# A change to a kernel

A Trainium2 kernel in Tile for eight cores. Each change is traced through the code before it is run; then its result is given, and at the end why.

## The inputs

From the reference program:

~~~python
kernel_name = 'mk_adj_resnorm_d2_adj_r2_2b12ed'
_drawn_inputs = setup_float32
def setup_float32(seed: int=0):
    np.random.seed(seed)
    _w = jnp.asarray
    def _rec_inputs():
        import jax
        import jax.numpy as jnp
        _gk = jax.random.key(0)
        x = -0.000929 + 1 * jax.random.normal(jax.random.fold_in(_gk, 1), (2048, 128), jnp.float32)
        _w = (1.0 + jnp.arange(2048, dtype=jnp.float32)) ** (-0.5)
        _w = _w / _w.mean()
        _pij = jnp.clip(0.000976562 * _w[:, None] * _w[None, :], 0.0, 1.0)
        _a = jax.random.uniform(jax.random.fold_in(_gk, 2), (2048, 2048)) < _pij
        _a = jnp.logical_or(_a, jnp.eye(2048, dtype=bool))
        _af = _a.astype(jnp.float32)
        _af = _af * jax.random.uniform(jax.random.fold_in(_gk, 3), (2048, 2048), jnp.float32, 0.05, 1)
        adj = _af
        return (x, adj)
    x, adj = _rec_inputs()
    def _L0_gnn_setup():
        import jax, jax.numpy as jnp
        import numpy as np
        N = 4096
        D = 128
        key = jax.random.key(0)
        kx, ka, kw1, kw2 = jax.random.split(key, 4)
        x = jax.random.normal(kx, (N, D), dtype=jnp.float32)
        A = jax.random.uniform(ka, (N, N), dtype=jnp.float32)
        s = 0.05
        W1 = jax.random.normal(kw1, (D, D), dtype=jnp.float32) * s
        b1 = jnp.zeros((D,), dtype=jnp.float32)
        W2 = jax.random.normal(kw2, (D, D), dtype=jnp.float32) * s
        b2 = jnp.zeros((D,), dtype=jnp.float32)
        return {'x': x, 'A': A, 'W1': W1, 'b1': b1, 'W2': W2, 'b2': b2}
    _L0_gnn_all = _L0_gnn_setup()
    _L0_gnn_in = {k: v for k, v in _L0_gnn_all.items() if k in ('W1', 'b1', 'W2', 'b2')}
    del _L0_gnn_all
    def _L1_gnn_setup():
        import jax, jax.numpy as jnp
        import numpy as np
        N = 4096
        F_IN = 128
        FILTERS = 128
        EDGE_PROB = 0.004
        key = jax.random.key(0)
        k_x, k_a, k_w1, k_w2, k_w3 = jax.random.split(key, 5)
        x = jax.random.normal(k_x, (N, F_IN), dtype=jnp.float32)
        A = (jax.random.uniform(k_a, (N, N)) < EDGE_PROB).astype(jnp.float32)
        scale = 1.0 / np.sqrt(F_IN)
        W1 = jax.random.normal(k_w1, (F_IN, FILTERS), dtype=jnp.float32) * scale
        W2 = jax.random.normal(k_w2, (F_IN, FILTERS), dtype=jnp.float32) * scale
        W3 = jax.random.normal(k_w3, (F_IN, FILTERS), dtype=jnp.float32) * scale
        return {'x': x, 'A': A, 'W1': W1, 'W2': W2, 'W3': W3}
    _L1_gnn_all = _L1_gnn_setup()
    _L1_gnn_in = {k: v for k, v in _L1_gnn_all.items() if k in ('W1', 'W2', 'W3')}
    del _L1_gnn_all
    return {'x': x, 'adj': adj, 'L0_gnn_W1': _L0_gnn_in['W1'], 'L0_gnn_b1': _L0_gnn_in['b1'], 'L0_gnn_W2': _L0_gnn_in['W2'], 'L0_gnn_b2': _L0_gnn_in['b2'], 'L1_gnn_W1': _L1_gnn_in['W1'], 'L1_gnn_W2': _L1_gnn_in['W2'], 'L1_gnn_W3': _L1_gnn_in['W3']}
def setup_float32(seed=0):
    import zlib
    import numpy as np
    out = dict(_drawn_inputs(seed))
    spreads = {'L0_gnn_b1': (0.0, 0.1), 'L0_gnn_b2': (0.0, 0.1)}
    factors = {}
    for name, (base, spread) in spreads.items():
        noise = np.random.default_rng([zlib.crc32(name.encode()), seed]).standard_normal(out[name].shape)
        drawn = base * np.exp(spread * noise) if base else spread * noise
        out[name] = jnp.asarray(drawn.astype(out[name].dtype))
    for name, factor in factors.items():
        out[name] = (out[name] * factor).astype(out[name].dtype)
    return out
def setup_inputs():
    return {k: jnp.asarray(v).astype(jnp.bfloat16) for k, v in setup_float32(0).items()}
~~~

## The kernel

This version passes the check below.

~~~python
import concourse.bass as bass
from concourse import mybir
from concourse.masks import make_identity
BF = mybir.dt.bfloat16
F32 = mybir.dt.float32
ACT = mybir.ActivationFunctionType
ALU = mybir.AluOpType
ENG = mybir.EngineType
GROUPS = [list(range(8))]
P = 128
F = 128
H = 64
def input_shard_spec():
    return {"adj": ("core_a", None)}
def kernel(tc, ins, outs):
    nc = tc.nc
    x, adj, out = ins["x"], ins["adj"], outs[0]
    a_src = adj[:, :].rearrange("(t p q) j -> t p q j", t=2, q=4)
    x_src = x[:, :].rearrange("(s t p q) f -> t p s q f", s=2, t=2, q=4)
    o_dst = out[:, :].rearrange("(s t p q) f -> t p s q f", s=2, t=2, q=4)
    with (
        tc.sbuf_pool(name="const", bufs=1) as cp,
        tc.sbuf_pool(name="work", bufs=1) as wp,
        tc.psum_pool(name="ptr", bufs=2) as ptr,
        tc.psum_pool(name="pmm", bufs=1) as pmm,
    ):
        every = {}
        mine = {}
        for t in range(2):
            for n in ("h", "o"):
                every[n, t] = wp.tile([P, 8, F], BF, name=f"ev_{n}{t}")
                mine[n, t] = wp.tile([P, F], BF, name=f"mi_{n}{t}")
            for n in ("u", "t", "v"):
                for h in range(2):
                    every[n, t, h] = wp.tile([P, 8, H], BF, name=f"ev_{n}{t}{h}")
                    mine[n, t, h] = wp.tile([P, H], BF, name=f"mi_{n}{t}{h}")
        with tc.manual_schedule(engines={ENG.PE, ENG.DVE, ENG.Activation, ENG.SP, ENG.Pool}):
            sem, comm = {}, {}
            blocks = []
            def leave():
                blocks.pop().__exit__(None, None, None)
            def enter(stream, *keys):
                if blocks:
                    leave()
                shared = [every[k][:] for k in keys]
                blocks.append(tc.collective(replica_groups=GROUPS, shared_outs=shared, sems=len(keys), stream=stream))
                comm["cur"] = cc = blocks[-1].__enter__()
                for k, one in zip(keys, cc.sems):
                    sem[k], comm[k] = one, cc
            def wait_entry():
                comm["cur"].wait_entry_barrier(synchronizes=[])
            def quarters(n):
                return [(n, t, h) for h in range(2) for t in range(2)]
            enter(0, ("h", 0), ("h", 1), *quarters("u"))
            junk = cp.tile([P, 512], BF, name="junk")
            nc.vector.memset(junk[:], 0.0)
            eps_y = cp.tile([P, 1], F32, name="eps_y")
            nc.vector.memset(eps_y[:], 1e-5)
            jact = cp.tile([P, 1], F32, name="jact")
            bank_no = [0]
            def bank(i, name, cols=F):
                bank_no[0] += 1
                return pmm.tile([P, cols], F32, name=f"{name}_{bank_no[0]}", tag=f"bank{i}")
            def warm(n, cols=128, i=5):
                jps = bank(i, "jps", cols)
                for _ in range(n):
                    nc.tensor.matmul(jps[:], junk[:, :P], junk[:, :cols], start=True, stop=True)
            xs = [cp.tile([P, 8, F], BF, name=f"xs{c}") for c in range(2)]
            anat = {(t, c): cp.tile([P, 1024], BF, name=f"anat{t}{c}") for t in range(2) for c in range(2)}
            w = {n: cp.tile([F, F], BF, name=f"w{n}") for n in (1, 2)}
            e0 = cp.tile([P, P], BF, name="e0")
            nc.vector.memset(e0[:], 0.0)
            nc.vector.memset(e0[0:1, :], 1.0)
            brow = {n: cp.tile([P, F], BF, name=f"brow{n}") for n in (1, 2)}
            for n in (1, 2):
                nc.vector.memset(brow[n][:], 0.0)
            wl = cp.tile([P, 3, F], BF, name="wl")
            xown = cp.tile([P, 2, F], BF, name="xown")
            nc.scalar.dma_start(out=xs[0][:].rearrange("p (s q) f -> p s q f", s=2), in_=x_src[0])
            nc.scalar.dma_start(out=w[1][:], in_=ins["L0_gnn_W1"][:, :])
            nc.scalar.activation(jact[:], eps_y[:], ACT.Abs_reciprocal_sqrt)
            pid = nc.sync.partition_id()
            q = bass.ds(pid & 3, 1)
            def load_a(t, c, lo=0, hi=2):
                src = a_src[t, :, q, :].squeeze(1).rearrange("p (s c j) -> p c s j", s=2, c=2)[:, c, lo:hi, :]
                dst = anat[t, c][:].rearrange("p (s j) -> p s j", s=2)[:, lo:hi, :]
                nc.sync.dma_start(out=dst, in_=src)
            load_a(0, 0, 0, 1)
            load_a(0, 0, 1, 2)
            load_a(0, 1)
            load_a(1, 0, 0, 1)
            nc.sync.dma_start(out=xs[1][:].rearrange("p (s q) f -> p s q f", s=2), in_=x_src[1])
            load_a(1, 0, 1, 2)
            load_a(1, 1, 0, 1)
            load_a(1, 1, 1, 2)
            nc.sync.dma_start(out=w[2][:], in_=ins["L0_gnn_W2"][:, :])
            for i in range(3):
                nc.sync.dma_start(out=wl[:, i, :], in_=ins[f"L1_gnn_W{3 - i}"][:, :])
            ident = cp.tile([P, P], BF, name="ident")
            make_identity(nc, ident[:])
            for n in (1, 2):
                nc.gpsimd.dma_start(out=brow[n][0:1, :], in_=ins[f"L0_gnn_b{n}"][:].unsqueeze(0))
            own = bass.ds(nc.gpsimd.partition_id(), 1)
            for t in range(2):
                nc.gpsimd.tensor_copy(xown[:, t, :], xs[t][:, own, :].squeeze(1))
            wc = cp.tile([P, 4, F], BF, name="wc")
            cmat = wc[:, 0, :]
            nc.vector.tensor_scalar_add(cmat, ident[:], -1.0 / F)
            ident3 = cp.tile([P, P], BF, name="ident3")
            nc.vector.tensor_scalar_mul(ident3[:], ident[:], 3.0)
            warm(7, 512)
            at = {(t, c): cp.tile([P, 8, P], BF, name=f"at{t}{c}") for t in range(2) for c in range(2)}
            turn = [0]
            def transposes(t, c, lo, hi, eng):
                i = turn[0] % 4
                turn[0] += 1
                pool, tag = (ptr, "pt") if i % 2 == 0 else (pmm, f"bank{4 + i // 2}")
                pt = pool.tile([P, hi - lo, P], BF, name=f"pt{turn[0]}", tag=tag)
                for r in range(lo, hi):
                    blk = anat[t, c][:].rearrange("p (s j q) -> p s q j", s=2, q=4)[:, r // 4, r % 4, :]
                    nc.tensor.transpose(pt[:, r - lo, :], blk, ident[:])
                dst = at[t, c][:, lo:hi, :]
                (nc.vector.tensor_copy if eng == "v" else nc.scalar.copy)(dst, pt[:])
            acc = {}
            def part(v, t, c, lo=0, hi=8, started=False):
                for r in range(lo, hi):
                    nc.tensor.matmul(acc[t][:], v[:, r, :], at[t, c][:, r, :], start=not started and c == 0 and r == 0, stop=c == 1 and r == 7)
            def to_sb(eng, src, name):
                d = wp.tile([P, F], BF, name=name)
                (nc.vector.tensor_copy if eng == "v" else nc.scalar.copy)(d[:], src)
                return d
            def send(*key, src=None):
                src = mine[key][:] if src is None else src
                cc = comm[key]
                inc = cc.remote_dma_broadcast_einops(every[key][:], src, remote_sem=sem[key], repeat="R p f -> S p R f")
                cc.wait_inc(sem[key], inc, acquire=[every[key][:]])
            def bias(dst, n):
                nc.tensor.matmul(dst, brow[n][:], e0[:, :dst.shape[-1]], start=True, stop=False)
            def relu(eng, src, name):
                d = wp.tile([P, P], BF, name=name)
                if eng == "v":
                    nc.vector.tensor_scalar_max(d[:], src, 0.0)
                else:
                    nc.scalar.activation(d[:], src, ACT.Relu)
                return d
            for t in range(2):
                acc[t] = bank(t, "acc")
            transposes(0, 0, 0, 4, "v")
            transposes(0, 0, 4, 8, "a")
            hp0 = bank(2, "hp")
            bias(hp0[:], 1)
            part(xs[0], 0, 0, 0, 4)
            transposes(0, 1, 0, 4, "v")
            transposes(0, 1, 4, 6, "v")
            transposes(0, 1, 6, 8, "a")
            part(xs[0], 0, 0, 4, 8)
            transposes(1, 0, 0, 4, "v")
            part(xs[1], 0, 1)
            transposes(1, 0, 4, 6, "v")
            transposes(1, 0, 6, 8, "a")
            ax0 = to_sb("v", acc[0][:], "ax0")
            def three(lhs, i, out):
                ps = bank(i, "wps", 3 * F)
                for j in range(3):
                    nc.tensor.matmul(ps[:, j * F:(j + 1) * F], lhs[:, j, :], cmat, start=True, stop=True)
                nc.scalar.copy(out, ps[:].rearrange("p (j f) -> p j f", j=3))
            cwT = cp.tile([P, 3, F], BF, name="cwT")
            xT = cp.tile([P, 2, P], BF, name="xT")
            part(xs[0], 1, 0, 0, 4)
            transposes(1, 1, 0, 2, "v")
            transposes(1, 1, 2, 4, "a")
            part(xs[0], 1, 0, 4, 6)
            transposes(1, 1, 4, 6, "v")
            nc.tensor.matmul(hp0[:], w[1][:], ax0[:], start=False, stop=True)
            hT0 = relu("a", hp0[:], "hT0")
            transposes(1, 1, 6, 8, "v")
            hp1 = [bank(0, "hp", H), bank(3, "hp", H)]
            for h in range(2):
                bias(hp1[h][:], 1)
            part(xs[0], 1, 0, 6, 8)
            part(xs[1], 1, 1, 0, 6)
            gp0 = bank(2, "gp")
            nc.tensor.matmul(gp0[:], hT0[:], w[2][:], start=True, stop=True)
            nc.scalar.copy(mine["h", 0][:], gp0[:])
            send("h", 0)
            part(xs[1], 1, 1, 6, 8)
            ax1 = to_sb("v", acc[1][:], "ax1")
            three(wl, 4, cwT[:])
            hT1 = wp.tile([P, P], BF, name="hT1")
            for h in range(2):
                nc.tensor.matmul(hp1[h][:], w[1][:], ax1[:, h * H:(h + 1) * H], start=False, stop=True)
            nc.vector.tensor_scalar_max(hT1[:, :H], hp1[0][:], 0.0)
            nc.scalar.activation(hT1[:, H:], hp1[1][:], ACT.Relu)
            gp1 = [bank(1, "gp", H), bank(2, "gp", H)]
            for h in range(2):
                nc.tensor.matmul(gp1[h][:], hT1[:], w[2][:, h * H:(h + 1) * H], start=True, stop=True)
            nc.vector.tensor_copy(mine["h", 1][:, :H], gp1[0][:])
            nc.scalar.copy(mine["h", 1][:, H:], gp1[1][:])
            send("h", 1)
            three(cwT, 5, wc[:, 1:4, :])
            pt = ptr.tile([P, 2, P], BF, name="ptx", tag="pt")
            for t in range(2):
                nc.tensor.transpose(pt[:, t, :], xown[:, t, :], ident[:])
            nc.vector.tensor_copy(xT[:], pt[:])
            for t in range(2):
                acc[t] = bank(t, "acc")
            cen = {t: ptr.tile([P, F], F32, name=f"cen{t}", tag="pt") for t in range(2)}
            up = {t: bank(4 + t, "up") for t in range(2)}
            sp = {t: bank(2 + t, "sp", 2 * F) for t in range(2)}
            def project(dst, lhs, lo, hi, first):
                nc.tensor.matmul(dst[:], lhs, wc[:, lo:hi, :], start=first, stop=not first)
            for t in range(2):
                bias(acc[t][:], 2)
            for t in range(2):
                part(every["h", 0], t, 0, started=True)
            project(cen[0], xT[:, 0, :], 0, 1, True)
            part(every["h", 1], 0, 1)
            rT0 = relu("v", acc[0][:], "rT0")
            part(every["h", 1], 1, 1)
            rT1 = relu("v", acc[1][:], "rT1")
            project(cen[0], rT0[:], 0, 1, False)
            project(cen[1], xT[:, 1, :], 0, 1, True)
            project(up[0], xT[:, 0, :], 1, 2, True)
            project(up[0], rT0[:], 1, 2, False)
            project(up[1], xT[:, 1, :], 1, 2, True)
            project(cen[1], rT1[:], 0, 1, False)
            project(up[1], rT1[:], 1, 2, False)
            for t, rT in ((0, rT0), (1, rT1)):
                project(sp[t], xT[:, t, :], 2, 4, True)
                project(sp[t], rT[:], 2, 4, False)
            warm(14, i=1)
            y = {t: wp.tile([P, F], BF, name=f"y{t}") for t in range(2)}
            side = {t: wp.tile([P, 2, F], F32, name=f"side{t}") for t in range(2)}
            sq = wp.tile([P, F], F32, name="sq")
            ss = {}
            def col(name):
                return wp.tile([P, 1], F32, name=name)
            def squares(name, src):
                a = col(f"ss{name}")
                nc.scalar.activation(sq[:, :src.shape[-1]], src, ACT.Square, accum_out=a[:])
                return a
            def rsqrt(name, a, eps):
                rs = col(f"rs{name}")
                nc.scalar.activation(rs[:], a[:], ACT.Abs_reciprocal_sqrt, scale=1.0 / F, bias=eps[:])
                return rs
            enter(1, *quarters("t"))
            wait_entry()
            rs = {}
            for t in range(2):
                rs[t] = rsqrt(f"y{t}", squares(f"y{t}", cen[t][:]), eps_y)
            for h in range(2):
                for t in range(2):
                    nc.vector.tensor_scalar_mul(mine["u", t, h][:], up[t][:, h * H:(h + 1) * H], rs[t][:])
                    send("u", t, h)
            enter(2, *quarters("v"))
            for t in range(2):
                nc.scalar.mul(y[t][:], cen[t][:], rs[t][:])
            for t in range(2):
                nc.vector.tensor_scalar_mul(side[t][:], sp[t][:].rearrange("p (j f) -> p j f", j=2), rs[t][:])
            zp = {(t, 0): bank(4 + t, "zp", H) for t in range(2)}
            for t in range(2):
                zp[t, 1] = ptr.tile([P, H], F32, name=f"zp{t}", tag="pt")
            def rows(out_ap, src, t, c, h, start, stop):
                for r in range(8):
                    nc.tensor.matmul(out_ap, at[t, c][:, r, :], every[src, c, h][:, r, :], start=start and r == 0, stop=stop and r == 7)
            def step(src, dst, j, order, after):
                ps = {}
                for h, t, c in order:
                    first = (h, t) not in ps
                    if first:
                        ps[h, t] = bank(2 * h + t, "st", H)
                    rows(ps[h, t][:], src, t, c, h, first, not first)
                    if not first:
                        nc.vector.tensor_tensor(mine[dst, t, h][:], ps[h, t][:], side[t][:, j, h * H:(h + 1) * H], op=ALU.add)
                        send(dst, t, h)
                        after.get((t, h), lambda: None)()
            step("u", "t", 0, ((0, 0, 0), (0, 1, 0), (0, 0, 1), (0, 1, 1), (1, 0, 0), (1, 0, 1), (1, 1, 0), (1, 1, 1)),
                 {(0, 1): wait_entry, (1, 1): lambda: enter(3, ("o", 0), ("o", 1))})
            def residual(h):
                for t in range(2):
                    nc.tensor.matmul(zp[t, h][:], ident3[:], y[t][:, h * H:(h + 1) * H], start=True, stop=False)
            residual(0)
            step("t", "v", 1, ((0, 0, 0), (0, 1, 0), (0, 1, 1), (0, 0, 1), (1, 1, 0), (1, 1, 1), (1, 0, 1), (1, 0, 0)),
                 {(0, 0): wait_entry})
            residual(1)
            eps_z, seen = {}, set()
            for h, t, c in ((0, 1, 1), (0, 0, 1), (0, 0, 0), (0, 1, 0), (1, 1, 1), (1, 1, 0), (1, 0, 1), (1, 0, 0)):
                last = (h, t) in seen
                seen.add((h, t))
                rows(zp[t, h][:], "v", t, c, h, False, last)
                if last and h == 0:
                    a = squares(f"zh{t}", zp[t, 0][:])
                    eps_z[t] = col(f"epsz{t}")
                    nc.vector.tensor_scalar(eps_z[t][:], a[:], 1.0 / F, 9e-5, op0=ALU.mult, op1=ALU.add)
                if last and h == 1:
                    rz = rsqrt(f"z{t}", squares(f"z{t}", zp[t, 1][:]), eps_z[t])
                    nc.vector.tensor_scalar_mul(mine["o", t][:, :H], zp[t, 0][:], rz[:])
                    nc.scalar.mul(mine["o", t][:, H:], zp[t, 1][:], rz[:])
                    send("o", t)
            leave()
            for t in (1, 0):
                nc.sync.dma_start(out=o_dst[t], in_=every["o", t][:].rearrange("p (s q) f -> p s q f", s=2))
~~~

## The check

Each version is built for the chip and then run in the instruction-level simulator with its race detector on. The run must end, and the outputs must be finite and agree with the reference within bounds. A version can fail by a data race, a semaphore race, a deadlock, NaN or inf, wrong values, a read of memory that it has not written, or a refusal by the build. The simulator fills memory that was never written with NaN and refuses most reads of bytes that still belong to an earlier tile. Tile gives a tile its slot at its first write; tiles of one tag take their slots in the order in which the code first writes them, while other ready work may be reordered; a deadlock over slots is found when the kernel is built.

## Change 1, to the kernel above

~~~diff
--- before.py
+++ after.py
@@ -11,13 +11,13 @@
 F = 128
 H = 64
 def input_shard_spec():
-    return {"adj": ("core_a", None)}
+    return {"adj": (("core_a", "core_b", "hbm"), None)}
 def kernel(tc, ins, outs):
     nc = tc.nc
     x, adj, out = ins["x"], ins["adj"], outs[0]
-    a_src = adj[:, :].rearrange("(t p q) j -> t p q j", t=2, q=4)
-    x_src = x[:, :].rearrange("(s t p q) f -> t p s q f", s=2, t=2, q=4)
-    o_dst = out[:, :].rearrange("(s t p q) f -> t p s q f", s=2, t=2, q=4)
+    a_src = adj[:, :].rearrange("(p t) j -> t p j", t=2)
+    x_src = x[:, :].rearrange("(r p t) f -> p r (t f)", r=8, t=2)
+    o_dst = out[:, :].rearrange("(p m h j) f -> m h p (j f)", m=2, h=2, j=4)
     with (
         tc.sbuf_pool(name="const", bufs=1) as cp,
         tc.sbuf_pool(name="work", bufs=1) as wp,
@@ -27,9 +27,11 @@
         every = {}
         mine = {}
         for t in range(2):
+            every["h", t] = wp.tile([P, 8, F], BF, name=f"ev_h{t}")
             for n in ("h", "o"):
-                every[n, t] = wp.tile([P, 8, F], BF, name=f"ev_{n}{t}")
                 mine[n, t] = wp.tile([P, F], BF, name=f"mi_{n}{t}")
+            for h in range(2):
+                every["o", t, h] = wp.tile([P, 4, F], BF, name=f"ev_o{t}{h}")
             for n in ("u", "t", "v"):
                 for h in range(2):
                     every[n, t, h] = wp.tile([P, 8, H], BF, name=f"ev_{n}{t}{h}")
@@ -56,6 +58,8 @@
             nc.vector.memset(junk[:], 0.0)
             eps_y = cp.tile([P, 1], F32, name="eps_y")
             nc.vector.memset(eps_y[:], 1e-5)
+            eps_9 = cp.tile([P, 1], F32, name="eps_9")
+            nc.vector.memset(eps_9[:], 9e-5)
             jact = cp.tile([P, 1], F32, name="jact")
             bank_no = [0]
             def bank(i, name, cols=F):
@@ -65,8 +69,8 @@
                 jps = bank(i, "jps", cols)
                 for _ in range(n):
                     nc.tensor.matmul(jps[:], junk[:, :P], junk[:, :cols], start=True, stop=True)
-            xs = [cp.tile([P, 8, F], BF, name=f"xs{c}") for c in range(2)]
-            anat = {(t, c): cp.tile([P, 1024], BF, name=f"anat{t}{c}") for t in range(2) for c in range(2)}
+            xs = cp.tile([P, 16, F], BF, name="xs")
+            anat = {t: cp.tile([P, 2048], BF, name=f"anat{t}") for t in range(2)}
             w = {n: cp.tile([F, F], BF, name=f"w{n}") for n in (1, 2)}
             e0 = cp.tile([P, P], BF, name="e0")
             nc.vector.memset(e0[:], 0.0)
@@ -76,63 +80,70 @@
                 nc.vector.memset(brow[n][:], 0.0)
             wl = cp.tile([P, 3, F], BF, name="wl")
             xown = cp.tile([P, 2, F], BF, name="xown")
-            nc.scalar.dma_start(out=xs[0][:].rearrange("p (s q) f -> p s q f", s=2), in_=x_src[0])
-            nc.scalar.dma_start(out=w[1][:], in_=ins["L0_gnn_W1"][:, :])
             nc.scalar.activation(jact[:], eps_y[:], ACT.Abs_reciprocal_sqrt)
-            pid = nc.sync.partition_id()
-            q = bass.ds(pid & 3, 1)
-            def load_a(t, c, lo=0, hi=2):
-                src = a_src[t, :, q, :].squeeze(1).rearrange("p (s c j) -> p c s j", s=2, c=2)[:, c, lo:hi, :]
-                dst = anat[t, c][:].rearrange("p (s j) -> p s j", s=2)[:, lo:hi, :]
-                nc.sync.dma_start(out=dst, in_=src)
-            load_a(0, 0, 0, 1)
-            load_a(0, 0, 1, 2)
-            load_a(0, 1)
-            load_a(1, 0, 0, 1)
-            nc.sync.dma_start(out=xs[1][:].rearrange("p (s q) f -> p s q f", s=2), in_=x_src[1])
-            load_a(1, 0, 1, 2)
-            load_a(1, 1, 0, 1)
-            load_a(1, 1, 1, 2)
+            def load_a(t, lo, hi):
+                nc.sync.dma_start(out=anat[t][:, lo * 512:hi * 512], in_=a_src[t, :, lo * 512:hi * 512])
+            def load_x(lo, hi):
+                nc.sync.dma_start(out=xs[:, 2 * lo:2 * hi, :].rearrange("p (r t) f -> p r (t f)", t=2), in_=x_src[:, lo:hi, :])
+            load_a(0, 0, 1)
+            load_x(0, 4)
+            load_a(0, 1, 2)
+            load_a(0, 2, 4)
+            load_x(4, 8)
+            load_a(1, 0, 2)
+            load_a(1, 2, 3)
+            nc.sync.dma_start(out=w[1][:], in_=ins["L0_gnn_W1"][:, :])
+            load_a(1, 3, 4)
             nc.sync.dma_start(out=w[2][:], in_=ins["L0_gnn_W2"][:, :])
-            for i in range(3):
+            for i in range(2):
                 nc.sync.dma_start(out=wl[:, i, :], in_=ins[f"L1_gnn_W{3 - i}"][:, :])
             ident = cp.tile([P, P], BF, name="ident")
             make_identity(nc, ident[:])
             for n in (1, 2):
                 nc.gpsimd.dma_start(out=brow[n][0:1, :], in_=ins[f"L0_gnn_b{n}"][:].unsqueeze(0))
             own = bass.ds(nc.gpsimd.partition_id(), 1)
-            for t in range(2):
-                nc.gpsimd.tensor_copy(xown[:, t, :], xs[t][:, own, :].squeeze(1))
+            nc.gpsimd.tensor_copy(xown[:], xs[:].rearrange("p (r t) f -> p r t f", t=2)[:, own, :, :].squeeze(1))
+            nc.gpsimd.dma_start(out=wl[:, 2, :], in_=ins["L1_gnn_W1"][:, :])
             wc = cp.tile([P, 4, F], BF, name="wc")
             cmat = wc[:, 0, :]
             nc.vector.tensor_scalar_add(cmat, ident[:], -1.0 / F)
-            ident3 = cp.tile([P, P], BF, name="ident3")
-            nc.vector.tensor_scalar_mul(ident3[:], ident[:], 3.0)
-            warm(7, 512)
-            at = {(t, c): cp.tile([P, 8, P], BF, name=f"at{t}{c}") for t in range(2) for c in range(2)}
+            spread = cp.tile([P, 2, 2, P], BF, name="spread")
+            nc.vector.memset(spread[:], 0.0)
+            for m in range(2):
+                for t in range(2):
+                    dst = spread[:, m, t, :].rearrange("p (i g u) -> p i g u", g=4, u=2)[:, :, :, t]
+                    src = ident[:].rearrange("p (i m g) -> p m i g", m=2, g=4)[:, m]
+                    nc.vector.tensor_scalar_mul(dst, src, 3.0)
+            warm(4, 512)
+            at = cp.tile([P, 16, 2, P], BF, name="at")
             turn = [0]
-            def transposes(t, c, lo, hi, eng):
+            def transposes(t, lo, hi, eng, own_bank=None):
                 i = turn[0] % 4
                 turn[0] += 1
                 pool, tag = (ptr, "pt") if i % 2 == 0 else (pmm, f"bank{4 + i // 2}")
+                if own_bank is not None:
+                    pool, tag = pmm, f"bank{own_bank}"
                 pt = pool.tile([P, hi - lo, P], BF, name=f"pt{turn[0]}", tag=tag)
-                for r in range(lo, hi):
-                    blk = anat[t, c][:].rearrange("p (s j q) -> p s q j", s=2, q=4)[:, r // 4, r % 4, :]
-                    nc.tensor.transpose(pt[:, r - lo, :], blk, ident[:])
-                dst = at[t, c][:, lo:hi, :]
+                for b in range(lo, hi):
+                    blk = anat[t][:].rearrange("p (r j c) -> p r c j", r=8, c=2)[:, b // 2, b % 2, :]
+                    nc.tensor.transpose(pt[:, b - lo, :], blk, ident[:])
+                dst = at[:, lo:hi, t, :]
                 (nc.vector.tensor_copy if eng == "v" else nc.scalar.copy)(dst, pt[:])
             acc = {}
-            def part(v, t, c, lo=0, hi=8, started=False):
-                for r in range(lo, hi):
-                    nc.tensor.matmul(acc[t][:], v[:, r, :], at[t, c][:, r, :], start=not started and c == 0 and r == 0, stop=c == 1 and r == 7)
+            def part(t, lo, hi):
+                for b in range(lo, hi):
+                    nc.tensor.matmul(acc[t][:], xs[:, b, :], at[:, b, t, :], start=b == 0, stop=b == 15)
+            def part2(t, c):
+                for r in range(8):
+                    nc.tensor.matmul(acc[t][:], every["h", c][:, r, :], at[:, 2 * r + c, t, :], start=False, stop=c == 1 and r == 7)
             def to_sb(eng, src, name):
                 d = wp.tile([P, F], BF, name=name)
                 (nc.vector.tensor_copy if eng == "v" else nc.scalar.copy)(d[:], src)
                 return d
-            def send(*key, src=None):
+            def send(*key, src=None, repeat="R p f -> S p R f"):
                 src = mine[key][:] if src is None else src
                 cc = comm[key]
-                inc = cc.remote_dma_broadcast_einops(every[key][:], src, remote_sem=sem[key], repeat="R p f -> S p R f")
+                inc = cc.remote_dma_broadcast_einops(every[key][:], src, remote_sem=sem[key], repeat=repeat)
                 cc.wait_inc(sem[key], inc, acquire=[every[key][:]])
             def bias(dst, n):
                 nc.tensor.matmul(dst, brow[n][:], e0[:, :dst.shape[-1]], start=True, stop=False)
@@ -145,20 +156,6 @@
                 return d
             for t in range(2):
                 acc[t] = bank(t, "acc")
-            transposes(0, 0, 0, 4, "v")
-            transposes(0, 0, 4, 8, "a")
-            hp0 = bank(2, "hp")
-            bias(hp0[:], 1)
-            part(xs[0], 0, 0, 0, 4)
-            transposes(0, 1, 0, 4, "v")
-            transposes(0, 1, 4, 6, "v")
-            transposes(0, 1, 6, 8, "a")
-            part(xs[0], 0, 0, 4, 8)
-            transposes(1, 0, 0, 4, "v")
-            part(xs[1], 0, 1)
-            transposes(1, 0, 4, 6, "v")
-            transposes(1, 0, 6, 8, "a")
-            ax0 = to_sb("v", acc[0][:], "ax0")
             def three(lhs, i, out):
                 ps = bank(i, "wps", 3 * F)
                 for j in range(3):
@@ -166,26 +163,39 @@
                 nc.scalar.copy(out, ps[:].rearrange("p (j f) -> p j f", j=3))
             cwT = cp.tile([P, 3, F], BF, name="cwT")
             xT = cp.tile([P, 2, P], BF, name="xT")
-            part(xs[0], 1, 0, 0, 4)
-            transposes(1, 1, 0, 2, "v")
-            transposes(1, 1, 2, 4, "a")
-            part(xs[0], 1, 0, 4, 6)
-            transposes(1, 1, 4, 6, "v")
+            transposes(0, 0, 4, "v")
+            warm(3, i=0)
+            hp0 = bank(2, "hp")
+            bias(hp0[:], 1)
+            part(0, 0, 4)
+            transposes(0, 4, 8, "v")
+            transposes(0, 8, 12, "a")
+            transposes(0, 12, 16, "v")
+            part(0, 4, 8)
+            part(0, 8, 16)
+            ax0 = to_sb("v", acc[0][:], "ax0")
+            transposes(1, 0, 4, "a")
+            transposes(1, 4, 8, "v")
+            transposes(1, 8, 10, "v")
+            transposes(1, 10, 12, "a")
+            part(1, 0, 4)
             nc.tensor.matmul(hp0[:], w[1][:], ax0[:], start=False, stop=True)
             hT0 = relu("a", hp0[:], "hT0")
-            transposes(1, 1, 6, 8, "v")
-            hp1 = [bank(0, "hp", H), bank(3, "hp", H)]
-            for h in range(2):
-                bias(hp1[h][:], 1)
-            part(xs[0], 1, 0, 6, 8)
-            part(xs[1], 1, 1, 0, 6)
+            part(1, 4, 6)
+            transposes(1, 12, 14, "v")
+            transposes(1, 14, 15, "a")
+            transposes(1, 15, 16, "v", 3)
+            part(1, 6, 12)
             gp0 = bank(2, "gp")
             nc.tensor.matmul(gp0[:], hT0[:], w[2][:], start=True, stop=True)
             nc.scalar.copy(mine["h", 0][:], gp0[:])
             send("h", 0)
-            part(xs[1], 1, 1, 6, 8)
+            part(1, 12, 16)
             ax1 = to_sb("v", acc[1][:], "ax1")
             three(wl, 4, cwT[:])
+            hp1 = [bank(0, "hp", H), bank(3, "hp", H)]
+            for h in range(2):
+                bias(hp1[h][:], 1)
             hT1 = wp.tile([P, P], BF, name="hT1")
             for h in range(2):
                 nc.tensor.matmul(hp1[h][:], w[1][:], ax1[:, h * H:(h + 1) * H], start=False, stop=True)
@@ -212,11 +222,11 @@
             for t in range(2):
                 bias(acc[t][:], 2)
             for t in range(2):
-                part(every["h", 0], t, 0, started=True)
+                part2(t, 0)
             project(cen[0], xT[:, 0, :], 0, 1, True)
-            part(every["h", 1], 0, 1)
+            part2(0, 1)
             rT0 = relu("v", acc[0][:], "rT0")
-            part(every["h", 1], 1, 1)
+            part2(1, 1)
             rT1 = relu("v", acc[1][:], "rT1")
             project(cen[0], rT0[:], 0, 1, False)
             project(cen[1], xT[:, 1, :], 0, 1, True)
@@ -260,9 +270,13 @@
             zp = {(t, 0): bank(4 + t, "zp", H) for t in range(2)}
             for t in range(2):
                 zp[t, 1] = ptr.tile([P, H], F32, name=f"zp{t}", tag="pt")
-            def rows(out_ap, src, t, c, h, start, stop):
+            def row_tile(b, t):
+                return at[:, b, t, :]
+            def out_tile(b, m):
+                return at[:, b, :, :].rearrange("p t (i m g) -> p m i g t", m=2, g=4)[:, m]
+            def rows(out_ap, src, t, c, h, start, stop, lhs=row_tile):
                 for r in range(8):
-                    nc.tensor.matmul(out_ap, at[t, c][:, r, :], every[src, c, h][:, r, :], start=start and r == 0, stop=stop and r == 7)
+                    nc.tensor.matmul(out_ap, lhs(2 * r + c, t), every[src, c, h][:, r, :], start=start and r == 0, stop=stop and r == 7)
             def step(src, dst, j, order, after):
                 ps = {}
                 for h, t, c in order:
@@ -275,28 +289,32 @@
                         send(dst, t, h)
                         after.get((t, h), lambda: None)()
             step("u", "t", 0, ((0, 0, 0), (0, 1, 0), (0, 0, 1), (0, 1, 1), (1, 0, 0), (1, 0, 1), (1, 1, 0), (1, 1, 1)),
-                 {(0, 1): wait_entry, (1, 1): lambda: enter(3, ("o", 0), ("o", 1))})
+                 {(0, 1): wait_entry})
             def residual(h):
                 for t in range(2):
-                    nc.tensor.matmul(zp[t, h][:], ident3[:], y[t][:, h * H:(h + 1) * H], start=True, stop=False)
+                    for m in range(2):
+                        nc.tensor.matmul(zp[m, h][:], spread[:, m, t, :], y[t][:, h * H:(h + 1) * H], start=t == 0, stop=False)
             residual(0)
             step("t", "v", 1, ((0, 0, 0), (0, 1, 0), (0, 1, 1), (0, 0, 1), (1, 1, 0), (1, 1, 1), (1, 0, 1), (1, 0, 0)),
-                 {(0, 0): wait_entry})
+                 {(0, 0): lambda: enter(3, *[("o", t, k) for t in (1, 0) for k in range(2)]), (1, 1): wait_entry})
             residual(1)
             eps_z, seen = {}, set()
             for h, t, c in ((0, 1, 1), (0, 0, 1), (0, 0, 0), (0, 1, 0), (1, 1, 1), (1, 1, 0), (1, 0, 1), (1, 0, 0)):
                 last = (h, t) in seen
                 seen.add((h, t))
-                rows(zp[t, h][:], "v", t, c, h, False, last)
+                rows(zp[t, h][:], "v", t, c, h, False, last, out_tile)
                 if last and h == 0:
                     a = squares(f"zh{t}", zp[t, 0][:])
                     eps_z[t] = col(f"epsz{t}")
-                    nc.vector.tensor_scalar(eps_z[t][:], a[:], 1.0 / F, 9e-5, op0=ALU.mult, op1=ALU.add)
+                    nc.scalar.activation(eps_z[t][:], a[:], ACT.Identity, scale=1.0 / F, bias=eps_9[:])
                 if last and h == 1:
                     rz = rsqrt(f"z{t}", squares(f"z{t}", zp[t, 1][:]), eps_z[t])
                     nc.vector.tensor_scalar_mul(mine["o", t][:, :H], zp[t, 0][:], rz[:])
                     nc.scalar.mul(mine["o", t][:, H:], zp[t, 1][:], rz[:])
-                    send("o", t)
+                    for k in range(2):
+                        src = mine["o", t][:].rearrange("(i k j) f -> i k j f", k=2, j=4)[:, k]
+                        send("o", t, k, src=src, repeat="R i j f -> S (R i) j f")
             leave()
             for t in (1, 0):
-                nc.sync.dma_start(out=o_dst[t], in_=every["o", t][:].rearrange("p (s q) f -> p s q f", s=2))
+                for k in range(2):
+                    nc.sync.dma_start(out=o_dst[t, k], in_=every["o", t, k][:].rearrange("p j f -> p (j f)"))
~~~

### Trace

1. The hunks in order.
- Spec and views: `adj` is sharded over three axes; `a_src`, `x_src` and `o_dst` get new row maps.
- Buffers: `every["o", t, h]` is [P,4,F], four tiles in place of two; `eps_9` is new; `xs` is one [P,16,F] tile; `anat[t]` is [P,2048].
- Loads: all `adj` and `x` loads are on sync; `w[1]` moves there; `wl[:, 2, :]` moves to gpsimd.
- `spread` replaces `ident3`; `at` is one [P,16,2,P] tile; `transposes` gains `own_bank`.
- `part` and `part2` take new indices; `send` takes `repeat`.
- First-layer order changes, with `warm(3, i=0)` in bank0 and one transpose in bank3.
- `rows` takes `lhs`; `residual` mixes both `t`.
- `enter(3)` moves into the second `step`, where its `wait_entry` moves from (0, 0) to (1, 1).
- `eps_z` moves to ScalarE; "o" goes in four sends and four stores.

2. Shard map. The old shard has 2·128·4 = 1024 rows, so `core_a` has size 2, and `pid & 3` picked within it. Old `x_src` index `s q` made core = 4s+q. Now a shard has 128·2 = 256 rows, eight shards, with `core_a` outermost as before. Is the order of `core_b` and `hbm` the low two bits of the partition id? The printed lines do not define the axes; their listing order fits. Nothing shown contradicts it.

3. First-layer indices. Local row is 2p+t. Block b=2r+c takes columns 256r+2j+c through `"p (r j c) -> p r c j"`, so at[j,b,t,p] = A[2p+t, 256r+2j+c]. `xs[j, 2r+c]` holds x row 256r+2j+c. For b=0, 7 and 15 these are (r,c) = (0,0), (3,1), (7,1) on both sides. `xown` takes r = own core, both t: rows 256·own+2p+t. `part2` pairs `every["h", c][:, r]` with block 2r+c, the same rows. The contraction agrees everywhere.

4. Are all blocks written before reads? For t=0 the transposes cover 0–4, 4–8, 8–12, 12–16. For t=1 they cover 0–4, 4–8, 8–10, 10–12, 12–14, 14–15, 15–16. `part(1, 4, 6)`, `part(1, 6, 12)` and `part(1, 12, 16)` each follow their writers. `load_a` ranges 0–1, 1–2, 2–4 and 0–2, 2–3, 3–4 cover 2048 columns; `load_x` covers r 0–8. `wl` indices 0, 1 come from sync, 2 from gpsimd, before `three(wl, 4, ...)`. Nothing is unwritten.

5. PSUM tags. Turns 0–3 use pt, bank4, pt, bank5. Turns 4–9 use pt, bank4, pt, bank5, pt, bank4. Turn 10 would be bank5 and uses bank3 instead. Does `warm(3, i=0)` collide with `acc[0]`, whose tile() came earlier? The slot goes at first write: jps writes first and is finished before `part(0, 0, 4)` writes `acc[0]`. bank3 then passes from the transpose to `hp1[1]`, then `sp[1]`, in code order. bank0 passes from `acc[0]` (read by `ax0`) to `hp1[0]`. bank2: hp0, gp0, gp1[1], sp[0]. No later tile is needed before an earlier one releases, so no slot cycle appears. Of the groups acc, hp0 and hp1, those open at the same time lie in different banks, so no `first_mm` clears another open group's bits, which per the Trainium skill's PSUM page would span the whole bank.

6. Output permutation. `out_tile` orders columns as (i,g,t) over p = 8i+4m+g, strides 8, 1, 128 elements inside a partition; dim 0 stays the partition, 16·4·2 = 128 columns. Output partition q = 8i+2g+t, local row 2p+t = 16i+8m+(2g+t). `spread[:, m, t, :]` at column 8i+2g+t holds 3·ident at 8i+4m+g: same order. Check i=15, m=1, g=3, t=1: column 127, p=127, row 255 = 240+8+7. Right.

7. `residual`: m=0 and m=1 start at t=0 and accumulate at t=1, in separate banks (4 and 5, or the two pt slots). Unwritten spread columns are zero from the memset. `rows(..., False, last, out_tile)` adds c=0 and c=1 once for each m. Complete sums.

8. `eps_z`: ScalarE computes a/F + 9e-5 with `eps_9` set at the start; the second half adds its own squares/F. Factor 3 on y makes 9e-5 = 9·1e-5. Same value as the VectorE form. `zp` is read only after its final matmul.

9. Collectives. After the first step's (0,1) send, `wait_entry` meets collective 2, which is current. In the second step the finishing order by (t,h) is (1,0), (0,0), (1,1), (0,1). At (0,0) `enter(3, ...)` leaves 2, already awaited; `comm` keeps collective 2 for later v sends, as collective 0 kept u sends after `enter(1)`. At (1,1) `wait_entry` meets collective 3, before any "o" send. Four keys receive four distinct semaphores, and each is waited for with its own `inc`. No shared count and no missing entry wait.

10. The "o" send. Source is `"(i k j) f -> i k j f"[:, k]`: partition 8i+4k+j, shape [16,4,F]. Destination `"R i j f -> S (R i) j f"` puts core R, i at partition 16R+i, slot j: 8·16 = 128 partitions, all four j written. Output row 16(16R+i)+8m+4k+j matches `o_dst[m, k]`. Does the source's j step of one partition in a later dim mis-address? The Trainium skill's DMA page warns that a plain SBUF-side pattern stepping partitions after dim 0 addresses inside the row. Here the pattern goes to an einops helper, which receives named dims and whose descriptors are not printed; whether it passes the view as written or splits it into rows is an omitted line. The question stays open, without a printed line that fails.

11. Remaining items: `spread` adds under 1 KiB; `brow` is loaded before the gpsimd copy that waits for x; GpSimd touches only SBUF; Identity is called by the ScalarE page a cheap function present in every table set.

12. Weighing: indices, slots, groups and entry waits close. The riskiest new access is the partition-split source of the "o" send; the map in step 10 closes its indices, while its lowering is left out, with wrong values the fallback. The forecast is a pass.

Verdict before the run: it passes the check (chance of passing: 71 in 100).

### Result

The version was refused by the build.

~~~text
AssertionError: matmul: the stationary operand (lhsT) lowers to [[4096, 128], [8, 16], [1, 4], [128, 2]], which must be a [K, M] pattern with exactly one free dimension (got 4 dims including the partition dim); slice or rearrange lhsT so its free dims merge (the compiler back end: "RHS AP can only have one free dimension")
~~~

## Trying a fix

The build refuses the stationary operand of a final-product matmul. In the message, 4096 is the partition step of `at` (16·2·128 elements) and 128 its partitions; the free dims are [8,16] for i, [1,4] for g and [128,2] for t. The changed `rows` passes `lhs(2 * r + c, t)`, and `out_tile` regroups the columns as i, g, t. From g to t the step jumps to 128, and i steps 8 rather than 4 past four g values, so nothing merges into the one free dimension allowed. `row_tile` and `spread[:, m, t, :]` are contiguous and lawful. This repair is to supply the same 128 columns as one run and keep the output permutation. A second tile filled once after the transposes does so, leaving `at`'s row order untouched for both steps.

~~~diff
--- before.py
+++ after.py
@@ -213,4 +213,10 @@
                 nc.tensor.transpose(pt[:, t, :], xown[:, t, :], ident[:])
             nc.vector.tensor_copy(xT[:], pt[:])
+            at_out = cp.tile([P, 16, 2, P], BF, name="at_out")
+            for m in range(2):
+                for t in range(2):
+                    dst = at_out[:, :, m, :].rearrange("p b (i g u) -> p u b i g", g=4, u=2)[:, t]
+                    src = at[:, :, t, :].rearrange("p b (i m g) -> p m b i g", m=2, g=4)[:, m]
+                    (nc.vector.tensor_copy if m == 0 else nc.scalar.copy)(dst, src)
             for t in range(2):
                 acc[t] = bank(t, "acc")
@@ -274,5 +280,5 @@
                 return at[:, b, t, :]
             def out_tile(b, m):
-                return at[:, b, :, :].rearrange("p t (i m g) -> p m i g t", m=2, g=4)[:, m]
+                return at_out[:, b, m, :]
             def rows(out_ap, src, t, c, h, start, stop, lhs=row_tile):
                 for r in range(8):
~~~

Each copy has shape [P,16,16,4]; over m and t the four fill all 4096 columns, so `at_out[:, b, m, :]` is one contiguous run in i, g, t order, and `spread` still matches it. The tile adds 8 KiB per partition, well within SBUF. The copies follow every transpose and touch no PSUM. The main remaining risk is the partition-split source of the "o" send, which the refusal may have hidden, together with the new collective order. Chance of passing: 72 in 100.

The patched version was refused by the build.

~~~text
AssertionError: an SBUF operand that walks partition rows in a dim other than its first is built with AP.rearrange_multi_partition, not passed as a plain AP: AP(tensor=Tile(name='mi_o1_125', shape=VecI64([128, 128]), dtype=dt.bfloat16, base_partition=0, manual_sbuf_range=None, manual_base_name=None, donated_from=None), offset=0, ap=[[1024, 16], [128, 4], [1, 128]], const_val=None, runtime_checks=(), dep_tracking_offset=None)
~~~

### A second try, on top of the first

The first fault is gone: the matmuls over `at_out` are accepted, and the build now stops at a fault they hid, the one step 10 left open. The message names `mi_o1`, which is `mine["o", 1]`, with ap [[1024, 16], [128, 4], [1, 128]]. The 1024 is i, eight rows of 128 elements; the 128 by 4 is j, one row each, so a later dim walks partitions. The changed `send("o", t, k, ...)` passes that view from plain `rearrange`. This repair uses the builder that the message names, `rearrange_multi_partition`. Whether its result may be indexed by `[:, k]` is not printed, so k is made outermost in the output partitions, q = 64k+4i+j, and the tile is sliced before the builder is called. `spread` and `at_out` must take that same order.

~~~diff
--- before.py
+++ after.py
@@ -112,7 +112,8 @@
             for m in range(2):
                 for t in range(2):
-                    dst = spread[:, m, t, :].rearrange("p (i g u) -> p i g u", g=4, u=2)[:, :, :, t]
-                    src = ident[:].rearrange("p (i m g) -> p m i g", m=2, g=4)[:, m]
-                    nc.vector.tensor_scalar_mul(dst, src, 3.0)
+                    for k in range(2):
+                        dst = spread[:, m, t, k * 64:(k + 1) * 64].rearrange("p (i g u) -> p i g u", g=2, u=2)[:, :, :, t]
+                        src = ident[:].rearrange("p (i m k g) -> p m k i g", m=2, k=2, g=2)[:, m, k]
+                        nc.vector.tensor_scalar_mul(dst, src, 3.0)
             warm(4, 512)
             at = cp.tile([P, 16, 2, P], BF, name="at")
@@ -216,7 +217,8 @@
             for m in range(2):
                 for t in range(2):
-                    dst = at_out[:, :, m, :].rearrange("p b (i g u) -> p u b i g", g=4, u=2)[:, t]
-                    src = at[:, :, t, :].rearrange("p b (i m g) -> p m b i g", m=2, g=4)[:, m]
-                    (nc.vector.tensor_copy if m == 0 else nc.scalar.copy)(dst, src)
+                    for k in range(2):
+                        dst = at_out[:, :, m, k * 64:(k + 1) * 64].rearrange("p b (i g u) -> p u b i g", g=2, u=2)[:, t]
+                        src = at[:, :, t, :].rearrange("p b (i m k g) -> p m k b i g", m=2, k=2, g=2)[:, m, k]
+                        (nc.vector.tensor_copy if m == 0 else nc.scalar.copy)(dst, src)
             for t in range(2):
                 acc[t] = bank(t, "acc")
@@ -319,5 +321,5 @@
                     nc.scalar.mul(mine["o", t][:, H:], zp[t, 1][:], rz[:])
                     for k in range(2):
-                        src = mine["o", t][:].rearrange("(i k j) f -> i k j f", k=2, j=4)[:, k]
+                        src = mine["o", t][k * 64:(k + 1) * 64, :].rearrange_multi_partition("(i j) f -> i j f", j=4)
                         send("o", t, k, src=src, repeat="R i j f -> S (R i) j f")
             leave()
~~~

Output partition 64k+4i+2g+t comes from column 8i+4m+2k+g, so its row is 16i+8m+4k+j with j = 2g+t, as `o_dst` expects; residual and product share the order. The source then holds [16,4,128] from 64 partitions. The signature of the named builder is inferred from `rearrange`, and the helper's handling of `(R i)` on the destination has not been reached by a shown result. Those two are the main risks. Chance of passing: 62 in 100.

The patched version passed the check.

The run confirms both cures: a merged stationary operand, and a send source built by `rearrange_multi_partition`. The call's form was guessed from `rearrange`, as the forecast said, and whether indexing its result by `[:, k]` would also have worked stays untested. The patch keeps the four sends and four stores, but adds an 8 KiB tile and eight copies on VectorE and ScalarE. The first try's "as one run" is stricter than the message, which asks for exactly one free dimension and names no step of 1. The patched version was not run on a chip.

## Why change 1 failed

Two rules of the build decide this case. The first message states that a stationary operand has exactly one free dim after merging. Neighbouring dims of count above 1 merge only where the outer step equals the inner step times its count. Before the change lhsT in `rows` was `at[t, c][:, r, :]`, contiguous, so the rule was met.

The second message states that an SBUF operand which walks partition rows in a later dim may not come as a plain AP. Before the change the source of each "o" send was `mine[key][:]`, with its partitions in dim 0 alone, and the repeat was `"R p f -> S p R f"`. Splitting partitions to gather four rows per destination partition introduced the later walk.

On a chip. The build refuses this version, so no program exists and nothing reaches a chip.

The trace in hindsight. Step 6 went wrong on the first fault. It wrote out the failing pattern itself, "strides 8, 1, 128 elements inside a partition", then checked only that partitions come from dim 0, that the columns number 128, that their order agrees with `spread`, and one sample row. It assumed that any element pattern within a partition may feed `lhsT`, and never asked whether the steps merge.

Step 10 asked the right question about the second fault and left it open. Step 12 called that source the riskiest access but named wrong values as the fallback and forecast a pass; the build refuses the plain view instead.

Step 5 also miscounts: turn 10 gives `i = 10 % 4 = 2`, which is tag "pt", not bank5, before `own_bank` sends it to bank3. That slip does not bear on the result.

To carry over. When a change feeds a rearranged view to a matmul as the stationary operand, write its free dims as step and count and check that they merge into one; a correct element count and order do not make the operand legal. Likewise, when a view of an SBUF tile passed as an operand still walks partitions in a dim after its first, build it with `rearrange_multi_partition`, as the message says, and check that the operation takes the result.
